# A change to a kernel

A Trainium2 kernel in raw Bass. Each change is traced through the code before it is run; then its result is given, and at the end why.

## The inputs

From the reference program:

~~~python
kernel_name = 'mk_adaln_ffn_d2_seqx_r4_a1afc7'
~~~

The reference program's inputs, by name, type and shape:

~~~text
x: float32 [32, 64, 1024]
cond_128: float32 [32, 128]
fside_S_0: float32 [64]
L0_cond_weight: float32 [64, 16, 9]
L0_cond_c_weight: float32 [64, 128]
L0_ffn_weight: float32 [1024, 1024]
L0_ffn_bias: float32 [1024]
L0_ffn_lora_A: float32 [3, 16, 1024]
L0_ffn_lora_B: float32 [3, 1024, 16]
L0_ffn_lora_start_indices: int32 [4]
L1_cond_W0: float32 [128, 128]
L1_cond_b0: float32 [128]
L1_cond_W1: float32 [128, 128]
L1_cond_b1: float32 [128]
L1_cond_W2: float32 [128, 8]
L1_cond_b2: float32 [8]
L1_cond_weight: float32 [8, 64, 64, 1]
L1_cond_bias_k: float32 [8, 64]
L1_ffn_A: float32 [64, 16, 1024]
L1_ffn_B: float32 [64, 1024, 16]
L1_ffn_Wr: float32 [64, 1024]
~~~

## The kernel

This version passes the check below. Parts that the changes do not touch are left out, as marked.

~~~python
from contextlib import ExitStack
import concourse.bass as bass
from concourse import mybir
F32 = mybir.dt.float32
F32R = mybir.dt.float32r
I32 = mybir.dt.int32
ALU = mybir.AluOpType
ACT = mybir.ActivationFunctionType
AX_X = mybir.AxisListType.X
P = 128
NB, C, L = 32, 64, 1024
GROUPS = 4
GB = NB // GROUPS
NT = GB * C // P
TOK = NT * P
CG, CI, TAPS = 4, 16, 9
PH = 8
Q = L // PH
NCH = L // P
HALF = 512
KR_E, RANK, TOPK = 64, 16, 16
LORA = 3 * 16
FIRST = (("ident", 128), ("cond", 32), ("c_weight", 64), ("fside", 1), ("b0", 1), ("b1", 1), ("w2", 8), ("b2", 8))
LATER = (("mix_b", 64), ("batch_row", 32), ("adapter", 1), ("one", 1), ("mix_w", 512))
LORA_LO = 64
LORA_M = LORA_LO + LORA
KC = 8
PIECES = 24
SLOTS = 3
RING = 24
LAG = 3
NEG = -3.0e38
def adaln_ffn_kernel(nc, conv_x, x, taps, pieces, first_consts, hidden_w, later_consts, lora_a, lora_b,
                     starts, wr, expand, out):
    with ExitStack() as ctx:
        def sb(name, shape, dt=F32):
            return ctx.enter_context(nc.sbuf_tensor(name, shape, dt))
        def sem(name):
            return ctx.enter_context(nc.semaphore(name))
# ... lines 40 to 49 left out
        toep = sb("toep", [P, CG, 2, P])
        ones = sb("ones", [P, P])
        cond_bc = sb("cond_bc", [P, NB, C])
# ... lines 53 to 72 left out
        consts1 = sb("consts1", [P, sum(w for _, w in FIRST)])
# ... lines 74 to 77 left out
        ctxs = sb("ctxs", [P, 2, NB])
        att = sb("att", [NB, 3, KC])
        attstat = sb("attstat", [NB, 3])
        att_t = sb("att_t", [P, NB])
        att_pair = sb("att_pair", [P, NB // 2, KC])
        def columns(tile, names, name):
            at = 0
            for n, w in names:
                if n == name:
                    return tile[:, at:at + w]
                at += w
        ident, cond_t, cw_t, fs, b0s, b1s, w2s, b2s = (columns(consts1, FIRST, n) for n, _ in FIRST)
        mixb, brow, acol, ecol, mixw = (columns(consts2, LATER, n) for n, _ in LATER)
# ... lines 91 to 101 left out
        diag = x1[0:C, 2:4, :].rearrange("p t n -> p (t n)").rearrange("p (b c) -> p b c", b=NB)
        banks = [ctx.enter_context(nc.psum_tensor(f"bank{i}", [P, HALF], F32)) for i in range(8)]
        s_first = sem("s_first")
        s_taps = sem("s_taps")
        s_later = sem("s_later")
# ... lines 107 to 112 left out
        s_p_ctx_bc = sem("s_p_ctx_bc")
        s_p_att = sem("s_p_att")
# ... lines 115 to 117 left out
        s_ctx_bc = sem("s_ctx_bc")
        s_mixb_bc = sem("s_mixb_bc")
        s_const_hi = sem("s_const_hi")
        s_ctx = sem("s_ctx")
        s_att = sem("s_att")
        s_mixb = sem("s_mixb")
# ... lines 124 to 142 left out
        s_ring = sem("s_ring")
        s_hi = sem("s_hi")
        s_lo = sem("s_lo")
# ... lines 146 to 160 left out
        s_stored = sem("s_stored")
        def raw_landed(eng, g, n):
            eng.wait_ge(s_raw[n % SLOTS], g * (16 * PIECES // SLOTS) + 16 * (n // SLOTS + 1))
        def u_conv(u, b):
            return u[:, :, b * C:(b + 1) * C].rearrange("p j (g o) -> p g j o", g=CG)
        def ring_conv(item):
            return ring[:, item % SLOTS, :].rearrange("p (g j o) -> p g j o", g=CG, j=PH)
        def load_taps(eng, p):
            j = PH - 1 - p
            eng.dma_start(toep[p * CI:(p + 1) * CI].rearrange("i g h n -> i g (h n)"),
                          taps[:, :, j:j + 2 * PH, :].rearrange("g i j o -> i g (j o)")).then_inc(s_taps, 16)
        def settled(eng):
            eng.sem_inc(s_settled, 1)
        CONV0, MIX0, H0 = 0, 8, 16
        block = ctx.enter_context(nc.Block())
        @block.sync
        def _(sp):
            def load_piece(n):
                sp.dma_start(raw[:, n % SLOTS, :], pieces[n % PIECES]).then_inc(s_raw[n % SLOTS], 16)
            def load_conv_in(g, t):
                sp.dma_start(conv_in[:, 2 * t:2 * t + 2].rearrange("p b g q -> p (b g q)"),
                             conv_x[bass.ds(g, 1), t].rearrange("a p n -> (a p) n")).then_inc(s_convin[t], 16)
            def load_x(g, t):
                sp.dma_start(x1[:, t, :], x[bass.ds(g, 1), t].rearrange("a p n -> (a p) n")).then_inc(s_x, 16)
            for p in range(1, PH, 2):
                load_taps(sp, p)
            sp.dma_start(consts1[:, :], first_consts).then_inc(s_first, 16)
            load_conv_in(0, 0)
            sp.dma_start(hidden_stage, hidden_w).then_inc(s_first, 16)
            load_conv_in(0, 1)
            load_piece(0)
            sp.dma_start(consts2[:, :], later_consts).then_inc(s_later, 16)
            load_conv_in(0, 2)
            load_conv_in(0, 3)
            load_piece(1)
            load_piece(2)
            def group(g, first, last):
                for n in range(PIECES):
                    sp.wait_ge(s_piece_lo, g * PIECES + n + 1)
                    load_piece(n + SLOTS)
                    if n == 0 and first:
                        sp.wait_ge(s_const_hi, 5)
                        sp.wait_ge(s_const_lo, 3)
                        load_x(0, 0)
                        load_x(0, 1)
                        sp.wait_ge(s_p_mixb_bc, 4)
                        load_x(0, 2)
                        load_x(0, 3)
                    if n == 1 and not last:
                        sp.wait_ge(s_conv, g * GB + GB)
                        for t in range(NT):
                            load_conv_in(g + 1, t)
                    if n == 21:
                        store_half(g, 0)
                store_half(g, 1)
                if not last:
                    sp.wait_ge(s_stored, g * (16 * 2 * NT) + 16 * 2 * NT)
                    for t in range(NT):
                        load_x(g + 1, t)
            def store_half(g, h):
                for t in range(NT):
                    sp.wait_ge(s_out, g * 8 + 8 + h * NT + t + 1)
                    sp.dma_start(out[bass.ds(g, 1), t, :, h * HALF:(h + 1) * HALF].rearrange("a p n -> (a p) n"),
                                 x1[:, t, h * HALF:(h + 1) * HALF]).then_inc(s_stored, 16)
            group(0, True, False)
            with sp.Fori(1, GROUPS - 1) as g:
                group(g, False, False)
            group(GROUPS - 1, False, True)
            sp.wait_ge(s_stored, 16 * 2 * NT * GROUPS)
            for n in range(SLOTS):
                sp.wait_ge(s_raw[n], 16 * (GROUPS * PIECES // SLOTS + 1))
        @block.gpsimd
        def _(pool):
            pool.memset(ones[:, :], 1.0).then_inc(s_ones, 1)
            pool.memset(lora_a_r[:, :, :].bitcast(F32), 0.0).then_inc(s_ones, 1)
            pool.memset(lora_s2[:, :].bitcast(F32), 0.0).then_inc(s_ones, 1)
            pool.wait_ge(s_ones, 3)
            pool.memset(lora_s2[96:P, :].bitcast(F32), 1.0).then_inc(s_ones, 1)
            pool.wait_ge(s_ones, 4)
            pool.wait_ge(s_att, 4)
            pool.wait_ge(s_later, 16)
            for k in range(KC):
                weight = att_pair[:, :, k:k + 1].to_broadcast([P, NB // 2, C])
                matrix = mixw[:, k:k + 1, :].to_broadcast([P, NB // 2, C])
                if k == 0:
                    pool.tensor_tensor(agg[:, :, :], weight, matrix, ALU.mult).then_inc(s_agg, 1)
                else:
                    pool.tensor_tensor(agg_part, weight, matrix, ALU.mult).then_inc(s_agg, 1)
                    pool.wait_ge(s_agg, 2 * k)
                    pool.tensor_tensor(agg[:, :, :], agg[:, :, :], agg_part, ALU.add).then_inc(s_agg, 1)
                    pool.wait_ge(s_agg, 2 * k + 1)
            pool.wait_ge(s_const_lo, 3)
            pool.memset(blockdiag[:, :, :], 0.0).then_inc(s_ones, 1)
            pool.wait_ge(s_ones, 5)
            with pool.Fori(0, GROUPS) as g:
                pool.wait_ge(s_conv, g * GB + 1)
                for b in range(2):
                    rows = slice(b * C, (b + 1) * C)
                    pool.tensor_copy(blockdiag[rows, :, rows],
                                     agg[rows, bass.ds(g * NT, NT), :]).then_inc(s_bd, 1)
        @block.scalar
        def _(act):
            for p in range(0, PH, 2):
                load_taps(act, p)
            act.dma_start(lora_a_raw, lora_a).then_inc(s_expand, 16)
            act.dma_start(starts_i[:, :], starts.to_broadcast([P, 4])).then_inc(s_starts, 16)
            act.dma_start(lora_b_stage, lora_b).then_inc(s_expand, 16)
            act.dma_start(wr_raw, wr).then_inc(s_expand, 16)
            act.dma_start(expand_stage, expand).then_inc(s_expand, 16)
            def hidden(n):
                act.wait_ge(s_p_hid, n + 1)
                if n == 0:
                    act.wait_ge(s_first, 32)
                act.activation(hid[:, n, :], banks[0][:, 0:NB], ACT.Gelu, bias=(b0s, b1s)[n]).then_inc(s_hid, 1)
            def spread_quarter(n, to, bank, landed, done):
                act.wait_ge(landed, n + 1)
                act.activation(to[:, n * GB:(n + 1) * GB, :].rearrange("p b c -> p (b c)"), banks[bank][:, :],
                               ACT.Copy).then_inc(done, 1)
            def logits_exp():
                act.wait_ge(s_att, 1)
                act.activation(att[:, 0, :], banks[2][0:NB, 0:KC], ACT.Exp, bias=attstat[:, 0:1],
                               accum_out=attstat[:, 1:2]).then_inc(s_att_exp, 1)
            def const_hi(n):
                act.wait_ge(s_expand, 64)
                act.wait_ge(s_ones, 4)
                to, of = ((lora_a_r[:, :, 0:LORA], lora_a_raw), (lora_m1[:, :], lora_b_stage),
                          (lora_m2[0:LORA_LO, :], x1[0:LORA_LO, 1, :]), (wr_r[:, :, 0:KR_E], wr_raw),
                          (expand_r[:, :], expand_stage))[n]
                act.activation(to, of, ACT.Copy).then_inc(s_const_hi, 1)
            def first_after_conv(b):
                if b == 0:
                    hidden(1)
                    spread_quarter(2, cond_bc, 3, s_p_ctx_bc, s_ctx_bc)
                    spread_quarter(3, cond_bc, 1, s_p_ctx_bc, s_ctx_bc)
                if b == 2:
                    logits_exp()
                if b in (3, 4, 5):
                    split_piece(0, b - 3)
                if b == 6:
                    const_hi(0)
            def split_piece(g, n):
                raw_landed(act, g, n)
                act.activation(piece_hi[:, n % SLOTS, :], raw[:, n % SLOTS, :], ACT.Copy).then_inc(s_piece_hi, 1)
            def next_piece(g, n):
                if 8 <= n < 16:
                    act.wait_ge(s_h, g * NCH + n - 7)
                elif n in (19, 23):
                    act.wait_ge(s_fin, g * 8 + n - 15)
                else:
                    act.wait_ge(s_piece_used, g * 14 + (n if n < 8 else n - 8 - (n > 19)) + 1)
                split_piece(g, n + SLOTS)
            def split_hi(g, item, to, of):
                act.wait_ge(s_ring, g * RING + item + 1)
                act.activation(to, of, ACT.Copy).then_inc(s_hi, 1)
            def group(g, first):
                if first:
                    hidden(0)
                    spread_quarter(0, cond_bc, 1, s_p_ctx_bc, s_ctx_bc)
                    spread_quarter(1, cond_bc, 2, s_p_ctx_bc, s_ctx_bc)
                for b in range(GB):
                    split_hi(g, CONV0 + b, u_conv(u_hi, b), ring_conv(CONV0 + b))
                    if first:
                        first_after_conv(b)
                next_piece(g, 0)
                act.wait_ge(s_lora_masked, g + 1)
                act.activation(lora_s1[0:LORA_M, :], lora_h[0:LORA_M, :], ACT.Identity,
                               bias=ecol[0:LORA_M, 0:1]).then_inc(s_lora_s, 1)
                act.activation(lora_s2[LORA_LO:LORA_M, :], lora_h[0:LORA, :], ACT.Copy).then_inc(s_lora_s, 1)
                if first:
                    for n in range(1, 5):
                        const_hi(n)
                    for n in range(4):
                        spread_quarter(n, mixb_bc, (5, 6, 7, 4)[n], s_p_mixb_bc, s_mixb_bc)
                for n in range(1, 8):
                    next_piece(g, n)
                for c in range(NCH):
                    split_hi(g, MIX0 + c, v_hi[:, c, :], ring[:, (MIX0 + c) % SLOTS, :])
                act.wait_ge(s_score, g + 1)
                act.activation(score_t[:, :], banks[4][:, :], ACT.Copy).then_inc(s_score_t, 1)
                next_piece(g, 8)
                act.wait_ge(s_topk, 7 * g + 3)
                for t in range(NT):
                    act.activation(expd[:, t, :], left[:, 1, t, :], ACT.Exp,
                                   bias=stat[:, 0, t:t + 1]).then_inc(s_exp, 1)
                next_piece(g, 9)
                act.wait_ge(s_gate_t, g + 1)
                act.activation(gate_r[0:KR_E, :], banks[6][0:KR_E, :], ACT.Copy).then_inc(s_gate_hi, 1)
                next_piece(g, 10)
                def spread(c):
                    act.wait_ge(s_spread, g * NCH + c + 1)
                    if c >= 2:
                        act.wait_ge(s_ring, g * RING + H0 + c - 1)
                    act.activation(gate_x[:, c % 2, :], banks[(7, 5)[c % 2]][:, :], ACT.Copy).then_inc(s_gate_x, 1)
                for c in range(0, NCH, 2):
                    spread(c)
                    spread(c + 1)
                    for k in (c, c + 1):
                        split_hi(g, H0 + k, u_hi[:, k, :], ring[:, (H0 + k) % SLOTS, :])
                        if k != c or c == NCH - 2:
                            next_piece(g, 11 + c // 2 + (k == NCH - 1))
                for n in range(16, PIECES):
                    next_piece(g, n)
            group(0, True)
            with act.Fori(1, GROUPS) as g:
                group(g, False)
        @block.vector
        def _(dve):
            dve.wait_ge(s_ones, 4)
            dve.sem_inc(s_out, 8)
            def diagonals(of, step, sem_of):
                dve.wait_ge(sem_of, step)
                dve.tensor_tensor(diag, ident[0:C, None, 0:C].to_broadcast([C, NB, C]),
                                  of[:, :, None].to_broadcast([C, NB, C]), ALU.mult).then_inc(sem_of, 1)
            def context():
                dve.wait_ge(s_first, 32)
                dve.wait_ge(s_p_ctx, 1)
                dve.tensor_scalar(ctxs[0:C, 0, :], banks[3][0:C, 0:NB], fs[0:C], None, ALU.add).then_inc(s_ctx, 1)
                diagonals(ctxs[0:C, 0, :], 1, s_ctx)
            def softmax_max():
                dve.wait_ge(s_p_logit, 1)
                dve.tensor_reduce(attstat[:, 0:1], banks[2][0:NB, 0:KC], AX_X, ALU.max, negate=True).then_inc(s_att, 1)
            def softmax():
                dve.wait_ge(s_att_exp, 1)
                dve.reciprocal(attstat[:, 2:3], attstat[:, 1:2]).then_inc(s_att, 1)
                dve.wait_ge(s_att, 2)
                dve.tensor_scalar(att[:, 1, :], att[:, 0, :], attstat[:, 2:3], None, ALU.mult).then_inc(s_att, 1)
                dve.wait_ge(s_att, 3)
                dve.tensor_tensor(att_diag[0:NB], ident[0:NB, 0:NB, None].to_broadcast([NB, NB, KC]),
                                  att[:, 1, None, :].to_broadcast([NB, NB, KC]), ALU.mult).then_inc(s_mixb, 1)
            def mix_weights():
                dve.wait_ge(s_p_att, 1)
                dve.tensor_copy(att_t[0:KC, :], banks[0][0:KC, 0:NB]).then_inc(s_mixb, 1)
                dve.wait_ge(s_p_att, 2)
                both = banks[1][:, 0:NB * KC].rearrange("p (t b k) -> p t b k", b=2, k=KC)
                dve.tensor_copy(att_pair[0:C], both[0:C, :, 0, :])
                dve.tensor_copy(att_pair[C:P], both[C:P, :, 1, :]).then_inc(s_att, 1)
            def mix_bias():
                dve.wait_ge(s_p_att, 3)
                dve.tensor_copy(ctxs[0:C, 1, :], banks[3][0:C, 0:NB]).then_inc(s_mixb, 1)
                dve.wait_ge(s_p_ctx_bc, 4)
                diagonals(ctxs[0:C, 1, :], 3, s_mixb)
            def adapters():
                step = 0
                def then(ins, wait=True):
                    nonlocal step
                    ins.then_inc(s_adapter, 1)
                    step += 1
                    if wait:
                        dve.wait_ge(s_adapter, step)
                dve.wait_ge(s_later, 16)
                dve.wait_ge(s_starts, 16)
                then(dve.tensor_copy(starts_f[:, :], starts_i[:, :]))
                for n in range(4):
                    then(dve.tensor_scalar(reached[:, n, :], brow, starts_f[:, n:n + 1], None, ALU.is_ge), n == 3)
                low, high = count[:, 0, :], count[:, 1, :]
                then(dve.tensor_scalar(low, reached[:, 0, :], -1.0, 2.0, ALU.mult, ALU.add))
                then(dve.tensor_tensor(low, low, reached[:, 1, :], ALU.mult))
                then(dve.tensor_tensor(low, low, reached[:, 0, :], ALU.add))
                then(dve.scalar_tensor_tensor(out=high, in0=reached[:, 3, :], scalar=3.0, in1=low,
                                              op0=ALU.add, op1=ALU.subtract))
                then(dve.tensor_tensor(high, high, reached[:, 2, :], ALU.mult))
                then(dve.tensor_tensor(high, high, low, ALU.add))
                then(dve.tensor_scalar(lora_mask[:, :], high, 2.0, acol, ALU.subtract, ALU.is_equal))
            def const_lo(n):
                dve.wait_ge(s_const_hi, (1, 2, 4)[n])
                to, of, hi = ((lora_a_r[:, :, LORA_LO:LORA_M], lora_a_raw, lora_a_r[:, :, 0:LORA]),
                              (lora_m2[LORA_LO:P, :], x1[LORA_LO:P, 1, :], lora_m1[LORA_LO:P, :]),
                              (wr_r[:, :, KR_E:P], wr_raw, wr_r[:, :, 0:KR_E]))[n]
                dve.tensor_tensor(to, of, hi.bitcast(F32), ALU.subtract).then_inc(s_const_lo, 1)
            def first_after_conv(b):
                if b == 1:
                    softmax_max()
                if b == 2:
                    softmax()
                if b == 3:
                    adapters()
                if b == 4:
                    mix_weights()
                if b in (4, 5, 6):
                    split_piece(0, b - 4)
                if b == 6:
                    mix_bias()
                if b == 7:
                    const_lo(0)
            def split_piece(g, n):
                dve.wait_ge(s_piece_hi, g * PIECES + n + 1)
                dve.tensor_tensor(piece_lo[:, n % SLOTS, :], raw[:, n % SLOTS, :],
                                  piece_hi[:, n % SLOTS, :].bitcast(F32), ALU.subtract).then_inc(s_piece_lo, 1)
            def ring_free(g, item):
                dve.wait_ge(s_lo, g * RING + item + 1)
            def split_lo(g, item, to, of, hi):
                dve.wait_ge(s_hi, g * RING + item + 1)
                dve.tensor_tensor(to, of, hi, ALU.subtract).then_inc(s_lo, 1)
            dve.sem_inc(s_lo, SLOTS)
            def group(g, first):
                def conv_lo(b):
                    split_lo(g, CONV0 + b, u_conv(u_lo, b), ring_conv(CONV0 + b), u_conv(u_hi, b).bitcast(F32))
                for b in range(GB):
                    if first and b == 0:
                        context()
                    dve.wait_ge(s_conv, g * GB + b + 1)
                    if b == 0:
                        dve.wait_ge(s_ctx_bc, 1)
                    ring_free(g, CONV0 + b)
                    bias = cond_bc[:, bass.ds(g * GB + b, 1), :].rearrange("p a (g o) -> p (a g) o", g=CG)
                    dve.tensor_tensor(ring_conv(CONV0 + b),
                                      banks[4 + b % 4][:, :].rearrange("p (g j o) -> p g j o", g=CG, j=PH),
                                      bias[:, :, None, :].to_broadcast([P, CG, PH, CI]), ALU.add).then_inc(s_ring, 1)
                    if b:
                        conv_lo(b - 1)
                    if first:
                        first_after_conv(b)
                conv_lo(GB - 1)
                split_piece(g, SLOTS)
                dve.wait_ge(s_lora_h, g + 1)
                mask = lora_mask[0:LORA_M, bass.ds(g * GB, GB)]
                dve.tensor_tensor(lora_h[0:LORA_M, :].rearrange("p (b c) -> p b c", b=GB),
                                  banks[4][0:LORA_M, :].rearrange("p (b c) -> p b c", b=GB),
                                  mask[:, :, None].to_broadcast([LORA_M, GB, C]), ALU.mult).then_inc(s_lora_masked, 1)
                dve.wait_ge(s_lora_s, 2 * g + 1)
                dve.wait_ge(s_lora_masked, g + 1)
                dve.tensor_tensor(lora_s2[0:LORA, :], lora_h[0:LORA, :], lora_s1[0:LORA, :].bitcast(F32),
                                  ALU.subtract).then_inc(s_lora_lo, 1)
                if first:
                    const_lo(1)
                    const_lo(2)
                split_piece(g, 4)
                split_piece(g, 5)
                dve.wait_ge(s_x, g * (16 * NT) + 16 * NT)
                for h in range(2):
                    for t in range(NT):
                        dve.wait_ge(s_ffn, g * 8 + h * NT + t + 1)
                        half = x1[:, t, h * HALF:(h + 1) * HALF]
                        dve.tensor_tensor(half, half, banks[4 * h + t][:, :], ALU.add).then_inc(s_x1, 1)
                    for n in ((6, 7, 8, 9), ())[h]:
                        split_piece(g, n)
                if first:
                    dve.wait_ge(s_mixb_bc, 4)
                def mix_lo(c):
                    split_lo(g, MIX0 + c, v_lo[:, c, :], ring[:, (MIX0 + c) % SLOTS, :], v_hi[:, c, :].bitcast(F32))
                for c in range(NCH):
                    dve.wait_ge(s_mix, g * NCH + c + 1)
                    ring_free(g, MIX0 + c)
                    bias = mixb_bc[:, bass.ds(g * GB, GB), :].rearrange("p b c -> p (b c)")
                    dve.tensor_tensor(ring[:, (MIX0 + c) % SLOTS, :], banks[1 + c % 3][:, :], bias,
                                      ALU.add).then_inc(s_ring, 1)
                    if c >= 2:
                        mix_lo(c - 2)
# ... lines 509 to 522 left out
                dve.tensor_scalar(stat[:, 0, :], top[:, :, 0:1].rearrange("p t a -> p (t a)"), -1.0, None,
                                  ALU.mult).then_inc(s_topk, 1)
                settled(dve)
                for t in range(NT):
# ... lines 527 to 549 left out
                for t in range(NT):
                    dve.tensor_scalar(gate[:, t, :], expd[:, t, :], stat[:, 2, t:t + 1], 2.0, ALU.mult,
                                      ALU.mult).then_inc(s_gate, 1)
                split_piece(g, 11)
                split_piece(g, 12)
# ... lines 555 to 559 left out
                def gated(c):
                    dve.wait_ge(s_h, g * NCH + c + 1)
                    dve.wait_ge(s_gate_x, g * NCH + c + 1)
                    ring_free(g, H0 + c)
                    dve.tensor_tensor(ring[:, (H0 + c) % SLOTS, :], banks[c % 4][:, :], gate_x[:, c % 2, :],
                                      ALU.mult).then_inc(s_ring, 1)
                for c in range(0, NCH, 2):
                    for k in (c, c + 1):
# ... lines 568 to 583 left out
            group(0, True)
            dve.wait_ge(s_ctx_bc, 4)
            with dve.Fori(1, GROUPS) as g:
                group(g, False)
        @block.tensor
        def _(pe):
            def context():
                pe.wait_ge(s_first, 16 * 2)
                pe.matmul(banks[3][0:C, 0:NB], cw_t, cond_t, start=True, stop=True).then_inc(s_p_ctx, 1)
            def hidden(n):
                if n:
                    pe.wait_ge(s_hid, 1)
                pe.matmul(banks[0][:, 0:NB], (w0s, w1s)[n], (cond_t, hid[:, 0, :])[n], start=True,
                          stop=True).then_inc(s_p_hid, 1)
            def logits():
                pe.wait_ge(s_hid, 2)
                pe.wait_ge(s_ctx_bc, 2)
                pe.matmul(banks[2][0:NB, 0:KC], hid[:, 1, :], w2s, start=True, stop=False)
                pe.matmul(banks[2][0:NB, 0:KC], ones[0:1, 0:NB], b2s[0:1, :], start=False,
                          stop=True).then_inc(s_p_logit, 1)
            def spread_diag(n, bank, sem_of):
                pe.matmul(banks[bank][:, :], ones[0:C, :], diag[:, n * GB:(n + 1) * GB, :].rearrange("p b c -> p (b c)"),
                          start=True, stop=True).then_inc(sem_of, 1)
            def first_after_conv(b):
                if b == 0:
                    pe.wait_ge(s_ones, 1)
                    pe.wait_ge(s_ctx, 2)
                    spread_diag(0, 1, s_p_ctx_bc)
                    spread_diag(1, 2, s_p_ctx_bc)
                if b == 1:
                    hidden(1)
                if b == 2:
                    spread_diag(2, 3, s_p_ctx_bc)
                    pe.wait_ge(s_ctx_bc, 1)
                    spread_diag(3, 1, s_p_ctx_bc)
                if b == 3:
                    logits()
                if b == 5:
                    pe.wait_ge(s_mixb, 1)
                    pe.transpose(banks[0][0:KC, 0:NB], att[:, 1, :], ident[0:NB, 0:NB]).then_inc(s_p_att, 1)
                    pe.wait_ge(s_ctx_bc, 4)
                    pe.matmul(banks[1][:, 0:NB * KC], ones[0:NB, :], att_diag[0:NB].rearrange("p b k -> p (b k)"),
                              start=True, stop=True).then_inc(s_p_att, 1)
                if b == 6:
                    pe.wait_ge(s_mixb, 2)
                    pe.wait_ge(s_later, 16)
                    pe.matmul(banks[3][0:C, 0:NB], mixb[0:KC, :], att_t[0:KC, :], start=True, stop=True).then_inc(s_p_att, 1)
            def product(to, left_hi, left_lo, right_hi, right_lo, first, last):
                pe.matmul(to, left_hi, right_hi, start=first, stop=False)
                pe.matmul(to, left_hi, right_lo, start=False, stop=False)
                return pe.matmul(to, left_lo, right_hi, start=False, stop=last)
            def piece_ready(g, n):
                pe.wait_ge(s_piece_lo, g * PIECES + n + 1)
            def split_done(g, item):
                pe.wait_ge(s_lo, g * RING + item + 1 + SLOTS)
            def columns_piece(n, c):
                return (piece_hi[:, n % SLOTS, c * HALF:(c + 1) * HALF], piece_lo[:, n % SLOTS, c * HALF:(c + 1) * HALF])
            def group(g, first):
                if first:
                    context()
                    hidden(0)
                    pe.wait_ge(s_taps, 16 * PH)
                for b in range(GB):
                    if b % 2 == 0:
                        pe.wait_ge(s_convin[b // 2], g * 16 + 16)
                    if b < 4:
                        pe.wait_ge(s_out, g * 8 + b + 1)
                    else:
                        pe.wait_ge(s_ring, g * RING + CONV0 + b - 3)
                    for cg in range(CG):
                        for h in range(2):
                            mm = pe.matmul(banks[4 + b % 4][:, cg * P:(cg + 1) * P], conv_in[:, b, cg, h:h + Q],
                                           toep[:, cg, 1 - h, :], start=(h == 0), stop=(h == 1))
                    mm.then_inc(s_conv, 1)
                    if first:
                        first_after_conv(b)
                def ffn_piece(n):
                    h, j = n // 4, n % 4
                    piece_ready(g, n)
                    for t in range(NT):
                        if n == 0:
                            pe.wait_ge(s_out, g * 8 + 4 + t + 1)
                            split_done(g, CONV0 + 2 * t + 1)
                        for c in range(2):
                            k = 2 * j + c
                            mm = product(banks[4 * h + t][:, :], u_hi[:, k, t * P:(t + 1) * P],
                                         u_lo[:, k, t * P:(t + 1) * P], *columns_piece(n, c), k == 0, False)
                        if t == NT - 1:
                            mm.then_inc(s_piece_used, 1)
                        if j == 3:
                            lora_second(h, t)
                def lora_second(h, t):
                    if t == 0:
                        pe.wait_ge(s_lora_s, 2 * g + 2)
                        pe.wait_ge(s_lora_lo, g + 1)
                        if first and h == 0:
                            pe.wait_ge(s_const_hi, 3)
                            pe.wait_ge(s_const_lo, 2)
                    pe.matmul(banks[4 * h + t][:, :], lora_s1[0:LORA_M, t * P:(t + 1) * P],
                              lora_m1[0:LORA_M, h * HALF:(h + 1) * HALF], start=False, stop=False)
                    pe.matmul(banks[4 * h + t][:, :], lora_s2[0:LORA_M + 1, t * P:(t + 1) * P],
                              lora_m2[0:LORA_M + 1, h * HALF:(h + 1) * HALF], start=False,
                              stop=True).then_inc(s_ffn, 1)
                ffn_piece(0)
                if first:
                    pe.wait_ge(s_const_lo, 1)
                for k in range(NCH):
                    for part in (u_hi, u_lo):
                        mm = pe.matmul(banks[4][0:LORA_M, :], lora_a_r[:, k, :], part[:, k, :],
                                       start=(k == 0 and part is u_hi), stop=(k == NCH - 1 and part is u_lo))
                mm.then_inc(s_lora_h, 1)
                if first:
                    pe.wait_ge(s_mixb, 4)
                    for n in range(3):
                        pe.wait_ge(s_ring, CONV0 + 6 + n)
                        spread_diag(n, 5 + n, s_p_mixb_bc)
                    pe.wait_ge(s_lora_masked, 1)
                    spread_diag(3, 4, s_p_mixb_bc)
                for n in (1, 2, 3):
                    ffn_piece(n)
                if first:
                    pe.wait_ge(s_mixb_bc, 4)
                pe.wait_ge(s_lora_masked, g + 1)
                for n in (4, 5, 6, 7):
                    ffn_piece(n)
                def mix(c):
                    if c == 0:
                        pe.wait_ge(s_bd, 2 * g + 2)
                        pe.wait_ge(s_x1, g * 8 + 4)
                    if c == 4:
                        pe.wait_ge(s_x1, g * 8 + 8)
                    if c >= 3:
                        pe.wait_ge(s_ring, g * RING + MIX0 + c - 2)
                    for t in range(NT):
                        mm = pe.matmul(banks[1 + c % 3][:, t * P:(t + 1) * P], x1[:, t, c * P:(c + 1) * P],
                                       blockdiag[:, t, :], start=True, stop=True)
                    mm.then_inc(s_mix, 1)
                def score(c):
                    split_done(g, MIX0 + c)
                    if first and c == 0:
                        pe.wait_ge(s_const_lo, 3)
                    if c == 0:
                        pe.wait_ge(s_x1, g * 8 + 5)
                    pe.matmul(banks[4][:, :], wr_r[:, c, :], v_hi[:, c, :], start=(c == 0), stop=False)
                    mm = pe.matmul(banks[4][:, :], wr_r[:, c, :], v_lo[:, c, :], start=False, stop=(c == NCH - 1))
                    if c == NCH - 1:
                        mm.then_inc(s_score, 1)
                def h_part(c, ks):
                    n = 8 + c
                    if ks[0] == 0:
                        piece_ready(g, n)
                        if c >= 4:
                            pe.wait_ge(s_ring, g * RING + H0 + c - 3)
                    for k in ks:
                        if c == 0:
# ... lines 739 to 744 left out
                def spread(c):
                    if c == 0:
                        pe.wait_ge(s_gate_hi, g + 1)
                        pe.wait_ge(s_gate_lo, g + 1)
                    if c >= 2:
                        pe.wait_ge(s_gate_x, g * NCH + c - 1)
                    pe.matmul(banks[(7, 5)[c % 2]][:, :], expand_r[:, c * P:(c + 1) * P], gate_r[:, :],
                              start=True, stop=True).then_inc(s_spread, 1)
                for c in range(NCH + LAG):
                    if c < NCH:
# ... lines 755 to 776 left out
                for n in range(16, PIECES):
# ... lines 778 to 783 left out
                    for t in range(NT):
# ... lines 785 to 790 left out
                        if j == 3:
                            mm.then_inc(s_fin, 1)
            group(0, True)
            with pe.Fori(1, GROUPS) as g:
                group(g, False)
def kernel(x, cond_128, fside_S_0, L0_cond_weight, L0_cond_c_weight, L0_ffn_weight, L0_ffn_bias,
           L0_ffn_lora_A, L0_ffn_lora_B, L0_ffn_lora_start_indices, L1_cond_W0, L1_cond_b0, L1_cond_W1,
           L1_cond_b1, L1_cond_W2, L1_cond_b2, L1_cond_weight, L1_cond_bias_k, L1_ffn_A, L1_ffn_B, L1_ffn_Wr):
    import numpy as np
    import concourse.bacc as bacc
    from concourse.bass_utils import run_bass_kernel_spmd
    x = np.asarray(x)
    padded = np.pad(x, ((0, 0), (0, 0), (TAPS // 2, TAPS // 2)))
    conv_x = padded.reshape(GROUPS, NT, 2, CG, CI, Q + 1, PH).transpose(0, 1, 6, 4, 2, 3, 5)
    taps = np.asarray(L0_cond_weight).reshape(CG, CI, CI, TAPS).transpose(0, 2, 3, 1)[:, :, ::-1, :]
    taps = np.pad(taps, ((0, 0), (0, 0), (PH - 1, PH - 1), (0, 0)))
    w = np.asarray(L0_ffn_weight).reshape(2, HALF, Q, 4, 2).transpose(0, 3, 2, 4, 1).reshape(8, P, L)
    a = np.asarray(L1_ffn_A).reshape(NCH, P, NCH, P).transpose(0, 3, 2, 1).reshape(8, P, L)
    b = (np.asarray(L1_ffn_B).transpose(0, 2, 1).reshape(4, 2, P, 2, HALF)
         .transpose(3, 0, 2, 1, 4).reshape(8, P, L))
    eye = np.eye(P, dtype=np.float32)
    rows = np.arange(P)
    adapter = (rows % LORA_LO) // RANK
    def side_by_side(names, parts):
        for (name, width), part in zip(names, parts, strict=True):
            assert part.shape[1] == width, name
        return np.concatenate([np.pad(v, ((0, P - v.shape[0]), (0, 0))) for v in parts], axis=1)
    mix_w = np.asarray(L1_cond_weight).reshape(KC, C, C).transpose(2, 0, 1).reshape(C, KC * C)
    adapters = np.asarray(L0_ffn_lora_B).transpose(0, 2, 1).reshape(LORA, L)
    adapters = np.pad(np.concatenate([adapters, np.asarray(L0_ffn_bias).reshape(1, L)]),
                      ((0, LORA_LO - LORA - 1), (0, 0)))
    arrays = {
# ... lines 823 to 831 left out
        "later_consts": side_by_side(LATER, [
            np.asarray(L1_cond_bias_k), np.tile(np.arange(NB, dtype=np.float32), (P, 1)),
# ... lines 834 to 839 left out
        "expand": np.tile(np.repeat(np.eye(KR_E, dtype=np.float32), RANK, axis=1), (2, 1)),
# ... lines 841 to 843 left out
    for name, v in arrays.items():
        arrays[name] = v = np.ascontiguousarray(v)
        aps[name] = nc.dram_tensor(name, v.shape, mybir.dt.from_np(v.dtype), kind="ExternalInput").ap()
    out = nc.dram_tensor("out", (GROUPS, NT, P, L), F32, kind="ExternalOutput").ap()
# ... lines 848 to 851 left out
~~~

## The check

Each version is built for the chip and then run in the instruction-level simulator with its race detector on. The run must end, and the outputs must be finite and agree with the reference within bounds. A version can fail by a data race, a semaphore race, a deadlock, NaN or inf, wrong values, a read of memory that it has not written, or a refusal by the build. The simulator fills memory that was never written with NaN and refuses most reads of bytes that still belong to an earlier tile.

## Change 1, to the kernel above

~~~diff
--- before.py
+++ after.py
@@ -165,10 +165,10 @@
             return u[:, :, b * C:(b + 1) * C].rearrange("p j (g o) -> p g j o", g=CG)
         def ring_conv(item):
             return ring[:, item % SLOTS, :].rearrange("p (g j o) -> p g j o", g=CG, j=PH)
-        def load_taps(eng, p):
-            j = PH - 1 - p
-            eng.dma_start(toep[p * CI:(p + 1) * CI].rearrange("i g h n -> i g (h n)"),
-                          taps[:, :, j:j + 2 * PH, :].rearrange("g i j o -> i g (j o)")).then_inc(s_taps, 16)
+        def load_taps(eng, cg):
+            tap, ci = CI, taps.shape[2] * CI
+            windows = bass.AP(taps.tensor, taps.offset + cg * CI * ci, [[tap, PH], [ci, CI], [1, 2 * P]])
+            eng.dma_start(toep[:, cg].rearrange("r h n -> r (h n)"), windows).then_inc(s_taps, 16)
         def settled(eng):
             eng.sem_inc(s_settled, 1)
         CONV0, MIX0, H0 = 0, 8, 16
@@ -182,9 +182,6 @@
                              conv_x[bass.ds(g, 1), t].rearrange("a p n -> (a p) n")).then_inc(s_convin[t], 16)
             def load_x(g, t):
                 sp.dma_start(x1[:, t, :], x[bass.ds(g, 1), t].rearrange("a p n -> (a p) n")).then_inc(s_x, 16)
-            for p in range(1, PH, 2):
-                load_taps(sp, p)
-            sp.dma_start(consts1[:, :], first_consts).then_inc(s_first, 16)
             load_conv_in(0, 0)
             sp.dma_start(hidden_stage, hidden_w).then_inc(s_first, 16)
             load_conv_in(0, 1)
@@ -260,8 +257,11 @@
                                      agg[rows, bass.ds(g * NT, NT), :]).then_inc(s_bd, 1)
         @block.scalar
         def _(act):
-            for p in range(0, PH, 2):
-                load_taps(act, p)
+            act.dma_start(consts1[:, :], first_consts).then_inc(s_first, 16)
+            load_taps(act, 0)
+            load_taps(act, 1)
+            load_taps(act, 2)
+            load_taps(act, 3)
             act.dma_start(lora_a_raw, lora_a).then_inc(s_expand, 16)
             act.dma_start(starts_i[:, :], starts.to_broadcast([P, 4])).then_inc(s_starts, 16)
             act.dma_start(lora_b_stage, lora_b).then_inc(s_expand, 16)
@@ -290,13 +290,14 @@
             def first_after_conv(b):
                 if b == 0:
                     hidden(1)
-                    spread_quarter(2, cond_bc, 3, s_p_ctx_bc, s_ctx_bc)
-                    spread_quarter(3, cond_bc, 1, s_p_ctx_bc, s_ctx_bc)
                 if b == 2:
+                    for n in range(1, 4):
+                        spread_quarter(n, cond_bc, (1, 2, 3, 1)[n], s_p_ctx_bc, s_ctx_bc)
+                if b == 3:
                     logits_exp()
                 if b in (3, 4, 5):
                     split_piece(0, b - 3)
-                if b == 6:
+                if b == 7:
                     const_hi(0)
             def split_piece(g, n):
                 raw_landed(act, g, n)
@@ -314,14 +315,14 @@
                 act.activation(to, of, ACT.Copy).then_inc(s_hi, 1)
             def group(g, first):
                 if first:
+                    spread_quarter(0, cond_bc, 1, s_p_ctx_bc, s_ctx_bc)
                     hidden(0)
-                    spread_quarter(0, cond_bc, 1, s_p_ctx_bc, s_ctx_bc)
-                    spread_quarter(1, cond_bc, 2, s_p_ctx_bc, s_ctx_bc)
                 for b in range(GB):
                     split_hi(g, CONV0 + b, u_conv(u_hi, b), ring_conv(CONV0 + b))
                     if first:
                         first_after_conv(b)
                 next_piece(g, 0)
+                next_piece(g, 1)
                 act.wait_ge(s_lora_masked, g + 1)
                 act.activation(lora_s1[0:LORA_M, :], lora_h[0:LORA_M, :], ACT.Identity,
                                bias=ecol[0:LORA_M, 0:1]).then_inc(s_lora_s, 1)
@@ -331,7 +332,7 @@
                         const_hi(n)
                     for n in range(4):
                         spread_quarter(n, mixb_bc, (5, 6, 7, 4)[n], s_p_mixb_bc, s_mixb_bc)
-                for n in range(1, 8):
+                for n in range(2, 8):
                     next_piece(g, n)
                 for c in range(NCH):
                     split_hi(g, MIX0 + c, v_hi[:, c, :], ring[:, (MIX0 + c) % SLOTS, :])
@@ -367,15 +368,15 @@
         def _(dve):
             dve.wait_ge(s_ones, 4)
             dve.sem_inc(s_out, 8)
-            def diagonals(of, step, sem_of):
-                dve.wait_ge(sem_of, step)
-                dve.tensor_tensor(diag, ident[0:C, None, 0:C].to_broadcast([C, NB, C]),
-                                  of[:, :, None].to_broadcast([C, NB, C]), ALU.mult).then_inc(sem_of, 1)
+            def diagonals(of, b0, b1, sem_of):
+                dve.tensor_tensor(diag[:, b0:b1, :], ident[0:C, None, 0:C].to_broadcast([C, b1 - b0, C]),
+                                  of[:, b0:b1, None].to_broadcast([C, b1 - b0, C]), ALU.mult).then_inc(sem_of, 1)
             def context():
                 dve.wait_ge(s_first, 32)
                 dve.wait_ge(s_p_ctx, 1)
                 dve.tensor_scalar(ctxs[0:C, 0, :], banks[3][0:C, 0:NB], fs[0:C], None, ALU.add).then_inc(s_ctx, 1)
-                diagonals(ctxs[0:C, 0, :], 1, s_ctx)
+                dve.wait_ge(s_ctx, 1)
+                diagonals(ctxs[0:C, 0, :], 0, GB, s_ctx)
             def softmax_max():
                 dve.wait_ge(s_p_logit, 1)
                 dve.tensor_reduce(attstat[:, 0:1], banks[2][0:NB, 0:KC], AX_X, ALU.max, negate=True).then_inc(s_att, 1)
@@ -398,7 +399,8 @@
                 dve.wait_ge(s_p_att, 3)
                 dve.tensor_copy(ctxs[0:C, 1, :], banks[3][0:C, 0:NB]).then_inc(s_mixb, 1)
                 dve.wait_ge(s_p_ctx_bc, 4)
-                diagonals(ctxs[0:C, 1, :], 3, s_mixb)
+                dve.wait_ge(s_mixb, 3)
+                diagonals(ctxs[0:C, 1, :], 0, NB, s_mixb)
             def adapters():
                 step = 0
                 def then(ins, wait=True):
@@ -428,20 +430,20 @@
                               (wr_r[:, :, KR_E:P], wr_raw, wr_r[:, :, 0:KR_E]))[n]
                 dve.tensor_tensor(to, of, hi.bitcast(F32), ALU.subtract).then_inc(s_const_lo, 1)
             def first_after_conv(b):
-                if b == 1:
+                if b == 0:
+                    diagonals(ctxs[0:C, 0, :], GB, NB, s_ctx)
+                if b == 3:
                     softmax_max()
-                if b == 2:
+                if b == 4:
                     softmax()
-                if b == 3:
-                    adapters()
-                if b == 4:
+                if b == 6:
                     mix_weights()
                 if b in (4, 5, 6):
                     split_piece(0, b - 4)
-                if b == 6:
-                    mix_bias()
-                if b == 7:
-                    const_lo(0)
+            def first_in_ffn0():
+                adapters()
+                const_lo(0)
+                mix_bias()
             def split_piece(g, n):
                 dve.wait_ge(s_piece_hi, g * PIECES + n + 1)
                 dve.tensor_tensor(piece_lo[:, n % SLOTS, :], raw[:, n % SLOTS, :],
@@ -472,6 +474,9 @@
                         first_after_conv(b)
                 conv_lo(GB - 1)
                 split_piece(g, SLOTS)
+                if first:
+                    first_in_ffn0()
+                split_piece(g, SLOTS + 1)
                 dve.wait_ge(s_lora_h, g + 1)
                 mask = lora_mask[0:LORA_M, bass.ds(g * GB, GB)]
                 dve.tensor_tensor(lora_h[0:LORA_M, :].rearrange("p (b c) -> p b c", b=GB),
@@ -484,7 +489,6 @@
                 if first:
                     const_lo(1)
                     const_lo(2)
-                split_piece(g, 4)
                 split_piece(g, 5)
                 dve.wait_ge(s_x, g * (16 * NT) + 16 * NT)
                 for h in range(2):
@@ -609,22 +613,23 @@
                     pe.wait_ge(s_ones, 1)
                     pe.wait_ge(s_ctx, 2)
                     spread_diag(0, 1, s_p_ctx_bc)
-                    spread_diag(1, 2, s_p_ctx_bc)
                 if b == 1:
                     hidden(1)
                 if b == 2:
+                    pe.wait_ge(s_ctx, 3)
+                    spread_diag(1, 2, s_p_ctx_bc)
                     spread_diag(2, 3, s_p_ctx_bc)
+                if b == 3:
                     pe.wait_ge(s_ctx_bc, 1)
                     spread_diag(3, 1, s_p_ctx_bc)
-                if b == 3:
                     logits()
-                if b == 5:
+                if b == 6:
                     pe.wait_ge(s_mixb, 1)
                     pe.transpose(banks[0][0:KC, 0:NB], att[:, 1, :], ident[0:NB, 0:NB]).then_inc(s_p_att, 1)
                     pe.wait_ge(s_ctx_bc, 4)
                     pe.matmul(banks[1][:, 0:NB * KC], ones[0:NB, :], att_diag[0:NB].rearrange("p b k -> p (b k)"),
                               start=True, stop=True).then_inc(s_p_att, 1)
-                if b == 6:
+                if b == 7:
                     pe.wait_ge(s_mixb, 2)
                     pe.wait_ge(s_later, 16)
                     pe.matmul(banks[3][0:C, 0:NB], mixb[0:KC, :], att_t[0:KC, :], start=True, stop=True).then_inc(s_p_att, 1)
@@ -642,7 +647,7 @@
                 if first:
                     context()
                     hidden(0)
-                    pe.wait_ge(s_taps, 16 * PH)
+                    pe.wait_ge(s_taps, 16 * CG)
                 for b in range(GB):
                     if b % 2 == 0:
                         pe.wait_ge(s_convin[b // 2], g * 16 + 16)
@@ -685,6 +690,7 @@
                               lora_m2[0:LORA_M + 1, h * HALF:(h + 1) * HALF], start=False,
                               stop=True).then_inc(s_ffn, 1)
                 ffn_piece(0)
+                ffn_piece(1)
                 if first:
                     pe.wait_ge(s_const_lo, 1)
                 for k in range(NCH):
@@ -692,6 +698,7 @@
                         mm = pe.matmul(banks[4][0:LORA_M, :], lora_a_r[:, k, :], part[:, k, :],
                                        start=(k == 0 and part is u_hi), stop=(k == NCH - 1 and part is u_lo))
                 mm.then_inc(s_lora_h, 1)
+                ffn_piece(2)
                 if first:
                     pe.wait_ge(s_mixb, 4)
                     for n in range(3):
@@ -699,8 +706,7 @@
                         spread_diag(n, 5 + n, s_p_mixb_bc)
                     pe.wait_ge(s_lora_masked, 1)
                     spread_diag(3, 4, s_p_mixb_bc)
-                for n in (1, 2, 3):
-                    ffn_piece(n)
+                ffn_piece(3)
                 if first:
                     pe.wait_ge(s_mixb_bc, 4)
                 pe.wait_ge(s_lora_masked, g + 1)
@@ -801,7 +807,7 @@
     from concourse.bass_utils import run_bass_kernel_spmd
     x = np.asarray(x)
     padded = np.pad(x, ((0, 0), (0, 0), (TAPS // 2, TAPS // 2)))
-    conv_x = padded.reshape(GROUPS, NT, 2, CG, CI, Q + 1, PH).transpose(0, 1, 6, 4, 2, 3, 5)
+    conv_x = padded.reshape(GROUPS, NT, 2, CG, CI, Q + 1, PH).transpose(0, 1, 6, 4, 2, 3, 5)[:, :, ::-1]
     taps = np.asarray(L0_cond_weight).reshape(CG, CI, CI, TAPS).transpose(0, 2, 3, 1)[:, :, ::-1, :]
     taps = np.pad(taps, ((0, 0), (0, 0), (PH - 1, PH - 1), (0, 0)))
     w = np.asarray(L0_ffn_weight).reshape(2, HALF, Q, 4, 2).transpose(0, 3, 2, 4, 1).reshape(8, P, L)
~~~

### Trace

1. The diff in order:
   - `load_taps`: source is a hand-built AP, one DMA per `cg` into `toep[:, cg]`, on `s_taps`.
   - SP drops its tap loads and the `consts1` load.
   - ACT issues `consts1` (`s_first`) and four tap loads.
   - ACT `first_after_conv`: quarters 1 to 3 of `cond_bc` move to b=2, `logits_exp` to 3, `const_hi(0)` to 7.
   - ACT `group`: quarter 0 before `hidden(0)`, and `next_piece(g, 1)` before the lora activations; the later loop starts at 2.
   - DVE: `diagonals` takes a batch range; `context` writes quarter 0; the rest at b=0.
   - DVE: softmax steps move later; `adapters`, `const_lo(0)`, `mix_bias` go to `first_in_ffn0`; `split_piece` 4 moves before the `s_lora_h` wait.
   - PE: spreads, logits and attention move one or more b later; `s_taps` wait is `16 * CG`; `ffn_piece(1)` goes before the lora matmuls and `ffn_piece(2)` after them.
   - Host: `conv_x` has its phase axis reversed.

2. Taps. Are the windows still the right ones? The padded `taps` is (4, 16, 23, 16), so `ci` = 23·16 = 368 and `cg * CI * ci` is the start of a channel group. Partition r = p'·16 + i reads from p'·16 + i·368, which is j = p', length 256 = 16 taps × 16 outputs. The old code used j = 7 − p, so the phases are reversed. `conv_x[:, :, ::-1]` reverses axis 2, the phase axis, to match. The largest read is 7·16 + 15·368 + 255 = 5887 inside a 16·368 = 5888 group, in bounds. `toep[:, cg]` is [128, 256] against a [8, 16, 256] source: equal element count, 32768, with the destination's partitions in dim 0. Whether the builder accepts unequal ranks the printed lines do not show. Four loads give 64 = `16 * CG`.

3. `s_first`: `consts1` now comes from ACT and `hidden_stage` from SP. All waits are for 32, both DMAs in full, so their order does not matter.

4. `diag` quarters. DVE `context` adds into `ctxs` (`s_ctx` 1), waits 1, and writes batches 0 to 7 (`s_ctx` 2). PE waits 2 and reads only 0 to 7 in `spread_diag(0, ...)`. DVE writes 8 to 31 at b=0 (`s_ctx` 3), disjoint bytes; PE waits 3 at b=2 before quarters 1 and 2, and is past it for quarter 3. `ctxs` was ready from `s_ctx` 1. Ordered.

5. PSUM banks in the prologue. Bank 3: `context` output is read by DVE before `s_ctx` 1; spread 2 follows `s_ctx` 3; the mixb matmul at b=7 follows `s_ctx_bc` 4. Bank 1: spread 3 waits `s_ctx_bc` 1, and the att matmul at b=6 waits 4. Bank 2: `logits` waits `s_ctx_bc` 2, after ACT read quarter 1. Bank 0: the transpose follows the `s_hid` 2 wait in `logits`. No bank conflict here.

6. Does the conv phase advance? ACT: quarter 0 (PE at b=0), `hidden(0)`, `split_hi(0)`, then `hidden(1)` with `s_p_hid` 2 from PE b=1. At b=2 ACT takes quarters 1 to 3; PE issues quarter 3 at b=3 after conv 3, whose `s_out` wait of 4 is met by the initial increment of 8. PE then waits `s_hid` 2 and `s_ctx_bc` 2, both from ACT. DVE b=3: `ring_free` asks `s_lo` 4 = 3 + `conv_lo(0)`; `conv_lo(2)` asks `s_hi` 3, done by ACT at b=2; `softmax_max` follows PE's logits. ACT `logits_exp` at b=3 then gets `s_att` 1, and DVE `softmax` at b=4 gets `s_att_exp` 1. DVE b=6 `mix_weights` gets `s_p_att` 2 from PE b=6, whose `s_mixb` 1 came at b=4. Piece splits 0 to 2 follow ACT's at b=3 to 5. The conv phase ends with PE, ACT and DVE running.

7. `first_in_ffn0` on DVE follows `split_piece(g, 3)`, which needs `s_piece_hi` 4. ACT reaches that in `next_piece(0, 0)` once `s_piece_used` is 1, from `ffn_piece(0)` on PE. `raw_landed` for piece 3 asks `s_raw[0]` 32; SP issues `load_piece(3)` at n=0 after `s_piece_lo` 1. That is met. `const_lo(0)` has `s_const_hi` 1 from ACT at b=7, and `mix_bias` has `s_p_att` 3 from PE at b=7.

8. The moved `next_piece(0, 1)` on ACT: it waits `s_piece_used` 2, which `ffn_piece(1)`, now before the lora matmuls, gives; `s_piece_lo` 2 was reached in the conv phase. It then runs `split_piece(0, 4)`, whose `raw_landed(act, 0, 4)` asks `s_raw[1]` ≥ 0 + 16·(4 // 3 + 1) = 32. Who brings the second 16? The prologue issues `load_piece` 0, 1, 2 only, so `s_raw[1]` stands at 16. Piece 4 is SP's `load_piece(n + SLOTS)` at n=1.

9. When does SP reach n=1 in the first group? After `load_piece(3)` at n=0 it executes `if n == 0 and first:` with `sp.wait_ge(s_const_hi, 5)`, `sp.wait_ge(s_const_lo, 3)`, two x loads and `sp.wait_ge(s_p_mixb_bc, 4)`. The diff leaves these unchanged. `s_const_hi` is incremented only by ACT's `const_hi`: once at b=7, and four times in `for n in range(1, 5)`, which sits after the lora activations and therefore after `next_piece(g, 1)` in ACT's program. So `s_const_hi` is 1 when ACT stops.

10. Can anything else break the cycle? SP waits for `s_const_hi` 5; ACT holds those four increments behind `s_raw[1]` 32; only SP issues piece loads, in program order. No other engine increments `s_raw[1]` or `s_const_hi`. DVE's `split_piece(g, SLOTS + 1)` then waits `s_piece_hi` 5, also from ACT, ahead of its lora mask; PE stops at `ffn_piece(3)` or earlier, at `spread_diag(3, ...)` waiting `s_lora_masked` 1. Before the change ACT did `next_piece(0, 0)`, lora, `const_hi(1..4)`, spreads, and only then `next_piece(0, 1)`, so SP was released first. The cycle does not depend on timing.

11. Remaining places: later groups lack the `first` block, so the same move would be harmless there. `ffn_piece(2)` moved after the lora matmuls waits `s_piece_lo` 3, done in the conv phase. The scratch views' aliases (`att_diag`, `agg_part`, stages) are in left-out lines, and `group`'s later portions are partly left out; neither bears on the cycle.

12. Ranking: the SP/ACT cycle in group 0 is certain on every schedule, before any output is stored. The unequal ranks of the tap DMA are a smaller risk at the build, and no race shows up in the prologue. The forecast is a deadlock: ACT on `s_raw[1]` for piece 4, SP on `s_const_hi` 5.

Verdict before the run: it deadlocks (chance of passing: 4 in 100).

### Result

The version failed with a data race.

~~~text
PsumBankConflict: PSUM bank conflict (core 0): PE WRITE(bank1) and the earlier DVE READ(bank1) both use PSUM bank 1, partitions 0-31, and nothing orders them: the earlier instruction is DVE instruction #24 and engine PE is only synchronized with DVE instructions through #23.
Prior Instruction I-1054 : DVE TensorCopy wait:S[s_p_att]>=2 out=[dt.float32@att_pair_set:[[128, 64], [1, 128]]] in=[dt.float32@bank1_set:[[512, 64], [16, 16], [1, 8]]] 
Current Instruction I-1855 :  PE Matmult wait:S[s_lo]>=7 out=[dt.float32@bank1_set:[[512, 128], [1, 512]]] in=[dt.float32r@piece_hi_set:[[3072, 128], [1, 512]], dt.float32r@u_hi_set+128:[[4096, 128], [1, 128]]] start_tensor_calc=True stop_tensor_calc=False tile_size=(128, 128) tile_position=(0, 0) 
~~~

## Trying a fix

`ffn_piece(0)` on PE writes `bank1` at t=1 after `s_lo` 7, which is `conv_lo(3)` at DVE b=4. The change moved `mix_weights` to b=6, so `s_piece_lo` 1 no longer covers its `bank1` reads; `s_mixb` 2 covers only the `att_t` copy before them. PE needs `s_att` 4, the increment after both `att_pair` copies. Bank 3 has the same slip: `mix_bias` reads it in `first_in_ffn0`, behind `split_piece(g, 3)`, which needs `ffn_piece(0)` finished. A PE wait there would deadlock; `mix_bias` at b=7 puts the read before `s_lo` 11. Steps 8 to 10 also hold: SP must issue `load_piece(4)` before waiting for `s_const_hi` 5, so its x block moves to n=1.

~~~diff
--- before.py
+++ after.py
@@ -196,5 +196,5 @@
                     sp.wait_ge(s_piece_lo, g * PIECES + n + 1)
                     load_piece(n + SLOTS)
-                    if n == 0 and first:
+                    if n == 1 and first:
                         sp.wait_ge(s_const_hi, 5)
                         sp.wait_ge(s_const_lo, 3)
@@ -441,8 +441,9 @@
                 if b in (4, 5, 6):
                     split_piece(0, b - 4)
+                if b == 7:
+                    mix_bias()
             def first_in_ffn0():
                 adapters()
                 const_lo(0)
-                mix_bias()
             def split_piece(g, n):
                 dve.wait_ge(s_piece_hi, g * PIECES + n + 1)
@@ -632,4 +633,5 @@
                 if b == 7:
                     pe.wait_ge(s_mixb, 2)
+                    pe.wait_ge(s_att, 4)
                     pe.wait_ge(s_later, 16)
                     pe.matmul(banks[3][0:C, 0:NB], mixb[0:KC, :], att_t[0:KC, :], start=True, stop=True).then_inc(s_p_att, 1)
~~~

PE reaches `ffn_piece(0)` only after both `bank1` copies, and its t=3 wait for `s_lo` 11 now follows the bank 3 read. At b=7 `mix_bias` needs `s_p_att` 3, which PE issues without waiting on DVE b=7. Piece 4 is loaded before SP blocks, so ACT reaches `const_hi(1)`; piece 5 follows `s_p_mixb_bc` 4, which PE supplies without it. The main risk is a scratch alias in left-out lines whose lifetime the moved steps changed. Chance of passing: 80 in 100.

The patched version passed the check.

The run confirms that the three hunks together pass; no hunk was tested alone, and the patched version was not run on a chip. The patch cures the fault. It gives up part of the change: `mix_bias`, with its `diagonals` over `NB` batches, returns to DVE's conv phase. "SP must issue `load_piece(4)`" holds for the order that the change gives ACT and DVE. With SP's block left at n=0, `next_piece(0, 1)` would have to go back behind ACT's `const_hi` calls, and DVE's `split_piece(g, SLOTS + 1)` back behind its lora mask and `const_lo(2)`; moving ACT's call alone leaves DVE waiting for `s_piece_hi` 5 ahead of the mask that ACT waits for. `s_att` 4 could wait until t=1.

## Why change 1 failed

The rule comes from the message and the Trainium skill's PSUM page: engines that share a bank and quadrant must be ordered. Before the change `mix_weights` ran at b=4 ahead of `split_piece(0, 0)`, so `piece_ready(g, 0)` protected the read. That page has a TensorE write against a VectorE read raise an error and return wrong data, so on a chip the results can be wrong when they overlap. Not run on a chip; six matmuls of t=0 come between, so overlap is not certain.

The trace in hindsight. Step 5 went wrong: "No bank conflict here." It followed each bank only to the next prologue writer and left out `ffn_piece(0)`, which writes banks 0 to 3. Step 12 repeats it: "no race shows up in the prologue". Step 1 also misreads the diff where it has PE's spreads and logits all move later: `logits()` stays at b=3, and spreads 0 and 2 stay at b=0 and b=2. That slip does not bear on the failure.

The cycle of steps 8 to 10 recounts correctly, but no run reached it: PE met the race first, and the patched version moves SP's block to n=1.

Step 7 closed `mix_bias` on its wait alone. In the failing version DVE reaches it only after `ffn_piece(0)` has overwritten `banks[3]`, which gives wrong values (not run). The patched version calls it at b=7, before `conv_lo(GB - 1)`.

To carry over. When a PSUM read moves later in an engine's program, find every later access to that bank by another engine, reads included, in the next phase too, and recheck that some wait ahead of that access, directly or through other engines, can still be met only after the read.
